# A change to a kernel

A Trainium2 kernel in raw Bass. Each change is traced through the code before it is run; then its result is given, and at the end why.

## The inputs

The reference program's inputs, by name, type and shape:

~~~text
x: float32 [32, 128, 128]
ctx_1024: float32 [32, 128, 128]
L0_xattn_Wq: float32 [128, 128]
L0_xattn_Wk: float32 [128, 128]
L0_xattn_Wv: float32 [128, 128]
L0_xattn_Wo: float32 [128, 128]
L0_ffn_norm_weight: float32 [128]
L0_ffn_router_w: float32 [8, 128]
L0_ffn_sw1: float32 [128, 512]
L0_ffn_sb1: float32 [512]
L0_ffn_sw2: float32 [512, 128]
L0_ffn_sb2: float32 [128]
L0_ffn_ew1: float32 [8, 128, 512]
L0_ffn_eb1: float32 [8, 512]
L0_ffn_ew2: float32 [8, 512, 128]
L0_ffn_eb2: float32 [8, 128]
L1_xattn_w_q: float32 [128, 128]
L1_xattn_w_k: float32 [128, 128]
L1_xattn_w_v: float32 [128, 128]
L1_xattn_w_o: float32 [128, 128]
L1_ffn_Wg: float32 [8, 128]
L1_ffn_ln_scale: float32 [8, 128]
L1_ffn_ln_bias: float32 [8, 128]
L1_ffn_W1: float32 [8, 128, 32]
L1_ffn_b1: float32 [8, 32]
L1_ffn_W2: float32 [8, 32, 128]
L1_ffn_b2: float32 [8, 128]
~~~

## The kernel

This version passes the check below. Parts that the changes do not touch are left out, as marked.

~~~python
from contextlib import ExitStack
import numpy as np
import concourse.bass as bass
from concourse import mybir
P = 128
B = 32
H, D = 16, 8
BLK = 8
GB = 4
G = B // GB
GT = GB * P
E0, HID = 8, 512
NE = E0 + 1
HB = HID // P
E1, H1 = 8, 32
NB1 = E1 * H1 // P
# ... lines 17 to 28 stand in the diff
CHUNK = 4
HALF = B // 2
HBLK = (2 * HALF * P + E0 * (P - 1)) // P
HCHUNK = -(-HBLK // CHUNK)
HSLOT = HCHUNK * CHUNK
# ... lines 34 to 36 left out
SCALE = float(1.0 / np.sqrt(np.float32(D)))
# ... lines 38 to 45 left out
def wait(eng, sem, value):
    if not (isinstance(value, int) and value <= 0):
        eng.wait_ge(sem, value)
def slot_of(k):
    return k // HBLK * HSLOT + k % HBLK
def chunk_blocks(c):
    first = c // HCHUNK * HBLK
# ... lines 53 to 55 left out
class Kernel:
# ... lines 57 to 62 left out
    def sem(self, name):
        self.open_sems.append(self.nc.alloc_semaphore(name=name))
        return self.open_sems[-1]
# ... lines 66 to 69 left out
    def sems(self, prefix, names):
        return {n: self.sem(f"{prefix}_{n}") for n in names.split()}
    def build(self):
        nc = self.nc
        with self.ctx:
# ... lines 75 to 91 left out
            self.xs = nc.dram_tensor("xs", (NSLOT * P, P), F32)
# ... lines 93 to 95 left out
            self.half = self.sb("half", [P, 8])
            self.zero = self.sb("zero", [P, 1])
            self.iota8 = self.sb("iota8", [P, 8])
            self.psum = self.ctx.enter_context(nc.psum_tensor("psum", [P, 8, 512], F32))
# ... lines 100 to 104 left out
    def consts(self):
        nc = self.nc
        done = self.const_done = nc.alloc_semaphore(name="const_done")
        ii = self.sb("iota_int", [P, 8], mybir.dt.int32)
        with nc.Block() as block:
            @block.gpsimd
            def _(pool):
                nc.gpsimd.memset(self.ident[:], 0.0).then_inc(done, 1)
                pool.wait_ge(done, 1)
                nc.gpsimd.affine_select(out=self.ident[:], in_=self.ident[:], compare_op=ALU.not_equal, fill=1.0,
                                        base=0, pattern=[[-1, P]], channel_multiplier=1).then_inc(done, 1)
                nc.gpsimd.iota(ii[:], pattern=[[1, 8]], base=0, channel_multiplier=0).then_inc(done, 1)
                pool.wait_ge(done, 3)
                nc.gpsimd.tensor_copy(self.ident16[:], self.ident[:]).then_inc(done, 1)
                nc.gpsimd.tensor_copy(self.iota8[:], ii[:]).then_inc(done, 1)
                nc.gpsimd.memset(self.half[:], -0.5).then_inc(done, 1)
                nc.gpsimd.memset(self.zero[:], 0.0).then_inc(done, 1)
                nc.gpsimd.memset(self.zeros[:], 0.0).then_inc(done, 1)
                nc.gpsimd.memset(self.slots[:], 0).then_inc(done, 1)
    def make_head_rows(self, pool, done, part):
        nc = self.nc
        if part == 0:
            nc.gpsimd.memset(self.head_rows[:], 0.0).then_inc(done, 1)
        pool.wait_ge(done, 1 + part)
        nc.gpsimd.affine_select(out=self.head_rows[:], in_=self.head_rows[:], compare_op=ALU.not_equal, fill=1.0,
                                base=-STACK_ROWS - BLK * part, pattern=[[-2 * BLK, 2], [-1, BLK], [0, P]],
                                channel_multiplier=1).then_inc(done, 1)
    def transpose_in(self, pe, bank, src, **kw):
        for j in range(GB):
            last = self.nc.tensor.transpose(self.psum[:, bank, j * P:(j + 1) * P], src[:, j * P:(j + 1) * P],
                                            self.ident[:])
        return last
    def attention(self, l):
        nc, ps = self.nc, self.psum
        rope = l == 0
        s = self.sems(f"a{l}", """w_in stats mv veps rstd xn xn_tr c_tr xT cT mm_q mm_k v_mm
            t1_q t2_q rot_q t1_k t2_k rot_k high_q high_k rest_q rest_k mid_q mid_k low_q low_k v_out
            zeroed head_rows head_cols p1 negmax nm_zero split_high split nm_tr nm_out
            p2 exps v_zero v_st pv u_out u_tr den y y_tr yT o_mm x_add routed0 routed""")
# ... lines 144 to 158 stand in the diff
            v_all = sb("v", [P, B, P])
            parts = [sb(f"{n}_parts", [P, 2, 3, GT], BF16) for n in "qk"]
            q_stack = sb("q_stack", [P, SLOTS, BLK * GT], BF16)
            k_stack = sb("k_stack", [P, 2, SLOTS, BLK * GT], BF16)
# ... lines 163 to 166 left out
            negmax = sb("negmax", [P, 2, 2, BLK])
            nm_cols = sb("nm_cols", [P, 2, P], BF16)
            nm_parts = nm_cols[:, :, STACK_ROWS:P].rearrange("p r (a n b) -> p r a n b", a=2, n=2)
# ... lines 170 to 177 left out
            t2 = [sb(f"t2_{n}", [P, GT]) for n in "qk"] if rope else None
            rot = [sb(f"rot_{n}", [P, GT]) for n in "qk"] if rope else None
            rest = [sb(f"rest_{n}", [P, GT]) for n in "qk"]
# ... lines 181 to 183 left out
            weights = ((w_q, w_qs), (w_k, w_ks))
            cos4 = self.rope_t[:, 0:1].to_broadcast([P, GB, P])
            sin4 = self.rope_t[:, 1:2].to_broadcast([P, GB, P])
            pt = self.temp[:].rearrange("p (r a) n -> p r (a n)", r=2).rearrange("p r (a b t) -> p r a b t", a=2, b=4)
            P1_BANK, P2_BANK, A_BANK, B_BANK, PV_BANK, TAIL_BANK = 0, 2, 4, 5, 6, 7
            nm_psum = ps[:, PV_BANK].bitcast(BF16)[:, 4 * P:5 * P]
            sums = ps[:, TAIL_BANK, 0:2 * P].rearrange("p (m c) -> p m c", c=32)[:, :, 0:V_COLS].rearrange(
                "p m (n d) -> p m n d", n=2)
            y_heads = y[:].rearrange("p (n m d) -> p m n d", n=2, m=BLK)
# ... lines 193 to 205 stand in the diff
                    def load_c(g):
                        wait(sp, s["c_tr"], g - 1)
                        sp.dma_start(four(self.c_in[:, g % 2]), self.ins["ctx"][:, bass.ts(g, GB)],
                                     ).then_inc(c_in[g % 2], 16)
                    if l == 0:
                        sp.dma_start(self.x[:, 0:GB], self.ins["x"][:, 0:GB]).then_inc(x_in[0], 16)
                    load_c(0)
                    sp.dma_start(self.attn_w[:], self.ins[f"attn_w{l}"]).then_inc(s["w_in"], 16)
                    if rope:
                        sp.dma_start(self.rope_t[:], self.ins["rope"]).then_inc(s["w_in"], 16)
                    load_c(1)
                    if l == 1:
                        self.ffn1_load(sp)
                    if l == 0:
# ... lines 220 to 253 stand in the diff
                def _(pool):
                    if l == 0:
                        for part in range(2):
                            self.make_head_rows(pool, s["head_rows"], part)
# ... lines 258 to 261 left out
                    for r in range(2):
                        nc.gpsimd.memset(v_heads[:, r, :, :, D:D + 1], 1.0).then_inc(s["v_st"], 1)
                    def gather(b):
                        wait(pool, s["routed"], b - HALF - YG + 1)
                        for n in range(2):
                            pool.indirect_dma_start(yg[:, b % YG, n], None, self.ys[:],
                                                    bass.IndirectOffsetOnAxis(self.slots[:, b, n:n + 1], 0),
                                                    ).then_inc(gathered[b % YG], 16)
                    def inverse_std(g):
# ... lines 271 to 273 left out
                        wait(pool, s["xn"], 2 * (g - 1))
                        nc.gpsimd.tensor_tensor(rstd[:, g % 2], veps[:, g % 2], self.half[:, 0:GB], ALU.pow).then_inc(s["rstd"], 1)
                    def rotate(w, g):
                        n = qk[w]
                        pool.wait_ge(s["t1_" + n], g + 1)
                        pool.wait_ge(s["t2_" + n], g + 1)
                        nc.gpsimd.tensor_tensor(rot[w][:], rot[w][:], t2[w][:], ALU.add).then_inc(s["rot_" + n], 1)
                    def remainder(w, g):
                        n = qk[w]
                        pool.wait_ge(s["high_" + n], g + 1)
                        wait(pool, s["low_" + n], g)
                        nc.gpsimd.tensor_tensor(rest[w][:], rot[w][:], parts[w][:, g % 2, 0], ALU.subtract,
                                                ).then_inc(s["rest_" + n], 1)
                    def low(w, g):
                        n = qk[w]
                        pool.wait_ge(s["mid_" + n], g + 1)
                        nc.gpsimd.tensor_tensor(parts[w][:, g % 2, 2], rest[w][:], parts[w][:, g % 2, 1], ALU.subtract,
                                                ).then_inc(s["low_" + n], 1)
                    def values(b):
                        pool.wait_ge(s["v_out"], b // GB + 1)
# ... lines 294 to 296 left out
                        nc.gpsimd.tensor_copy(v_heads[:, b % 2, :, :, 0:D],
                                              v_all[:, b].rearrange("p (n m d) -> p n m d", n=2, d=D),
                                              ).then_inc(s["v_st"], 1)
                    def split(b):
# ... lines 301 to 305 left out
                        nc.gpsimd.tensor_tensor(nm_parts[:, r, :, 1], negmax[:, r], nm_parts[:, r, :, 0],
                                                ALU.subtract).then_inc(s["split"], 1)
                    for t in range(FIRST, B + 2):
                        if 0 <= t - 1 < B:
# ... lines 310 to 326 stand in the diff
                            gather(t + GATHER)
                        if l == 1 and t == 0:
                            self.ffn1_weights_pool(pool)
                    if l == 1:
                        self.ffn1_pool(pool)
                @block.scalar
                def _(act):
                    def copy_c(g):
                        act.wait_ge(s["c_tr"], g + 1)
                        wait(act, s["v_mm"], g - 1)
                        wait(act, s["mm_k"], (2 if rope else 1) * (g - 1))
                        nc.scalar.activation(self.cT[:, g % 2], ps[:, B_BANK], ACT.Copy).then_inc(s["cT"], 1)
# ... lines 339 to 345 stand in the diff
                    def high(w, g):
# ... lines 347 to 355 stand in the diff
                        act.wait_ge(s["rest_" + n], g + 1)
                        nc.scalar.activation(parts[w][:, g % 2, 1], rest[w][:], ACT.Copy).then_inc(s["mid_" + n], 1)
                    def exp(unit, b):
                        n = 2 * b + unit
                        bank = p2_bank(b, unit)
                        act.wait_ge(s["p2"], n + 1)
# ... lines 362 to 365 left out
                    def copy_u(b):
                        act.wait_ge(s["pv"], 2 * b + 2)
                        wait(act, s["u_tr"], b)
                        nc.scalar.activation(u[:].rearrange("p a t -> p (a t)"), ps[:, PV_BANK, 0:2 * P], ACT.Copy,
                                             ).then_inc(s["u_out"], 1)
                    def copy_nm(b):
                        act.wait_ge(s["nm_tr"], b + 1)
                        wait(act, s["p2"], 2 * (b - SLOTS * GB) + 2)
                        rows = q_stack[STACK_ROWS:P, b // GB % SLOTS].rearrange(
                            "p (b j t) -> p b j t", b=BLK, j=GB)[:, :, b % GB]
                        nc.scalar.activation(rows, nm_psum[STACK_ROWS:P].unsqueeze(1).to_broadcast(
                            [MAX_ROWS, BLK, P]), ACT.Copy).then_inc(s["nm_out"], 1)
                    def copy_yT(b):
# ... lines 379 to 396 stand in the diff
                        if 0 <= t - 2 < B:
                            exp(0, t - 2)
                        if late and 0 <= t - 3 < B:
                            copy_u(t - 3)
                        if 0 <= t - 1 < B:
# ... lines 402 to 411 stand in the diff
                        if l == 0 and t >= 0 and t % GB == 1 and t < B:
                            rows = self.xs[:].rearrange("(c p) d -> p c d", p=P)
                            act.dma_start(rows[:, bass.ts(t // GB, n)], self.zeros[:].unsqueeze(1).to_broadcast([P, n, P]),
                                          ).then_inc(self.cleared_rows, 16)
                        if l == 1 and t == 4:
                            self.ffn1_weights_act(act)
                    if l == 1:
                        self.ffn1_act(act, B_BANK, A_BANK, P1_BANK, PV_BANK)
                @block.vector
                def _(dve):
                    def head_columns(slot):
                        if l == 0:
                            dve.wait_ge(s["head_rows"], 3)
                        for par in range(2):
                            rows = k_stack[STACK_ROWS:P, par, slot].rearrange("p (b j t) -> p b j t", b=BLK, j=GB)
                            nc.vector.tensor_copy(rows, self.head_rows[STACK_ROWS:P, par].unsqueeze(2).to_broadcast(
                                [P - STACK_ROWS, BLK, GB, P])).then_inc(s["zeroed"], 1)
                    def routed(b):
                        dve.wait_ge(gathered[b % YG], 32 * ((b - HALF) // YG + 1))
                        nc.vector.scalar_tensor_tensor(self.x[:, b], yg[:, b % YG, 0], self.gates[:, b, 0:1],
                                                       self.x[:, b], ALU.mult, ALU.add).then_inc(s["routed0"], 1)
                    def routed_second(b):
                        dve.wait_ge(s["routed0"], b - HALF + 1)
                        nc.vector.scalar_tensor_tensor(self.x[:, b], yg[:, b % YG, 1], self.gates[:, b, 1:2],
                                                       self.x[:, b], ALU.mult, ALU.add).then_inc(s["routed"], 1)
                    def statistics(g, j):
# ... lines 438 to 447 left out
                        wait(dve, s["xn"], 2 * (g - 1))
                        nc.vector.bn_aggr(mv[:, g % 2, j], bn[:, g % 2, j]).then_inc(s["mv"], 1)
                    def norm(g, half):
                        dve.wait_ge(s["mv"], GB * (g + 1))
                        dve.wait_ge(s["rstd"], g + 1)
                        wait(dve, s["xn_tr"], g)
                        for j in (2 * half, 2 * half + 1):
                            last = nc.vector.tensor_scalar(self.xn[:, j * P:(j + 1) * P], self.x[:, GB * g + j],
                                                           mv[:, g % 2, j, 0:1], rstd[:, g % 2, j:j + 1], ALU.subtract, ALU.mult)
                        last.then_inc(s["xn"], 1)
                    def rotate(w, g):
                        n = qk[w]
# ... lines 460 to 478 stand in the diff
                        if unit == 0:
                            wait(dve, s["split"], b - 1)
                        nc.vector.tensor_reduce(negmax[:, b % 2, :, 2 * unit:2 * unit + 2].rearrange("p n b -> p b n"),
                                                ps[:, P1_BANK + unit % 2].rearrange("p (b n t) -> p b n t", b=2, n=2),
# ... lines 483 to 487 left out
                    def normalise(b):
                        dve.wait_ge(s["u_tr"], b + 1)
                        nc.vector.reciprocal(rden[:], sums[:, :, :, D]).then_inc(s["den"], 1)
                        dve.wait_ge(s["den"], b + 1)
                        wait(dve, s["y_tr"], b)
# ... lines 493 to 517 stand in the diff
                            add_x(t - 4)
                        if 0 <= t < B:
                            maxima(t, 0)
                            maxima(t, 1)
                        if 0 <= t - 3 < B:
# ... lines 523 to 526 left out
                        if l == 1 and t == 0:
                            self.ffn1_weights_dve(dve, TAIL_BANK)
                        if l == 1 and t >= B:
                            if t - B < 2:
# ... lines 531 to 537 stand in the diff
                        self.ffn1_dve(dve, s["x_add"], A_BANK, P2_BANK, TAIL_BANK)
# ... lines 539 to 554 stand in the diff
                        pe.wait_ge(c_in[g % 2], 16 * (g // 2 + 1))
# ... lines 556 to 565 stand in the diff
                        for j in range(GB):
                            last = nc.tensor.matmul(ps[:, B_BANK, bass.ts(j, P)], self.cT[:, g % 2, bass.ts(j, P)], w_v,
                                                    start=True, stop=True)
                        last.then_inc(s["v_mm"], 1)
                    def q_cols(b, blk, rows):
                        c0 = blk * GT + b % GB * P
                        return q_stack[0:rows, b // GB % SLOTS, c0:c0 + P]
                    def k_cols(b, blk, rows, par):
                        c0 = blk * GT + b % GB * P
                        return k_stack[0:rows, par, b // GB % SLOTS, c0:c0 + P]
                    def p1(b, unit):
                        wait(pe, s["negmax"], 4 * b + unit - 1)
                        for j in range(2):
                            blk = 2 * unit + j
                            last = nc.tensor.matmul(ps[:, P1_BANK + unit % 2, 2 * j * P:2 * (j + 1) * P],
                                                    q_cols(b, blk, STACK_ROWS), k_cols(b, blk, STACK_ROWS, slice(0, 2)),
                                                    start=True, stop=True)
                        last.then_inc(s["p1"], 1)
                    def p2(b, half):
                        pe.wait_ge(s["nm_out"], b + 1)
# ... lines 586 to 592 stand in the diff
                            pe.wait_ge(s["exps"], 2 * b + half - 1)
                        for par in range(2):
                            for j in range(4):
                                blk = 4 * half + j
                                last = nc.tensor.matmul(ps[:, p2_bank(b, half) + par, bass.ts(j, P)],
                                                        k_cols(b, blk, P, par), q_cols(b, blk, P), start=True, stop=True)
                        last.then_inc(s["p2"], 1)
                    def pv(b, half):
                        if half == 0:
# ... lines 602 to 605 left out
                        pe.wait_ge(s["exps"], 2 * b + half + 1)
# ... lines 607 to 625 left out
                        wait(pe, s["x_add"], b)
                        for n in range(2):
                            last = nc.tensor.transpose(ps[:, TAIL_BANK, bass.ts(n, P)], u[:, n], self.ident[:])
                        last.then_inc(s["u_tr"], 1)
# ... lines 630 to 657 stand in the diff
                            pv(t - 3, 1)
                        if 0 <= t - 4 < B:
                            output(t - 4)
                        if 0 <= t < B:
                            if t % GB == 0:
                                slot, turns = ring(t // GB)
# ... lines 664 to 675 stand in the diff
                            transpose_u(t - 3)
                        if 0 <= t - 2 < B:
                            p2(t - 2, 1)
                        if 0 <= t < B:
# ... lines 680 to 687 left out
    def ffn0(self):
        nc, ps = self.nc, self.psum
# ... lines 690 to 694 left out
        gathered = [self.sem(f"f0_gathered{g}") for g in range(G // 2)]
        chunk_in = [self.sem(f"f0_chunk_in{r}") for r in range(CHUNKS_IN)]
        stored = [self.sem(f"f0_stored{r}") for r in range(CHUNKS_OUT)]
        experts_in = [self.sem(f"f0_experts_in{r}") for r in range(2)]
# ... lines 699 to 704 left out
        xn = self.x_norm
        xT, outT = self.temp[:, 0:2], self.temp[:, 2]
        with ExitStack() as local:
# ... lines 708 to 746 left out
            after = sb("after", [1, HSLOT, E0 - 1], BF16)
# ... lines 748 to 772 left out
            with nc.Block() as block:
                @block.sync
                def _(sp):
                    for dst, name in ((b1[:], "f0_b1"), (b2[:], "f0_b2"), (rw[:], "f0_rw"), (nw[:], "f0_nw")):
                        sp.dma_start(dst, self.ins[name]).then_inc(s["small_in"], 16)
                    sp.dma_start(b_src[NE * HB:], self.ins["f0_b2"]).then_inc(s["b2_rows"], 16)
                    for n, e in enumerate(order):
                        if n == 2:
                            sp.wait_ge(s["b_low"], 1)
                            for part in range(3):
                                sp.dma_start(s_rows[part:part + 1], b_parts[E0 * HB:NE * HB, part]).then_inc(s["s_rows"], 16)
                        if n >= 2:
                            sp.wait_ge(s["w_lo"], 2 * n - 2)
                        for k, name in enumerate(("f0_w1", "f0_w2")):
                            sp.dma_start(w_in[:, n % 2, k], self.ins[name][:, e]).then_inc(experts_in[n % 2], 16)
                        if n == 3:
                            sp.wait_ge(s["b_low"], 1)
                            sp.wait_ge(s["rows_zero"], 2)
# ... lines 791 to 795 left out
                    def load(c):
                        first, end = chunk_blocks(c)
                        r = c % CHUNKS_IN * CHUNK
                        sp.dma_start(chunks[:, r:r + end - first], xs_rows[:, first:end]).then_inc(chunk_in[c % CHUNKS_IN], 16)
                    for c in range(NCHUNK):
                        if c % HCHUNK == 0:
                            sp.wait_ge(self.scattered[c // HCHUNK], 16 * 2 * HALF)
# ... lines 803 to 805 left out
                        if c + CHUNKS_IN < NCHUNK:
                            if (c + CHUNKS_IN) // HCHUNK == 1:
                                sp.wait_ge(self.scattered[1], 16 * 2 * HALF)
                            sp.wait_ge(s["bx_tr"], chunk_blocks(c)[1])
                            load(c + CHUNKS_IN)
                        first, end = chunk_blocks(c)
                        r = c % CHUNKS_OUT * CHUNK
                        sp.wait_ge(s["by"], end)
                        sp.dma_start(ys_rows[:, first:end], y_out[:, r:r + end - first]).then_inc(stored[c % CHUNKS_OUT], 16)
                    for r in range(CHUNKS_OUT):
                        sp.wait_ge(stored[r], 16 * len(range(r, NCHUNK, CHUNKS_OUT)))
                @block.gpsimd
                def _(pool):
# ... lines 819 to 824 left out
                    def scales(g):
                        pool.wait_ge(s["mv"], g + 1)
                        nc.gpsimd.tensor_scalar(veps[:, bass.ts(g, GB)], mv[:, bass.ts(g, GB), 1], 1.0 + EPS_RMS,
                                                EPS_LN * EPS_RMS, ALU.mult, ALU.add).then_inc(s["veps"], 1)
# ... lines 829 to 835 left out
                    def scatter(b):
                        h = b // HALF
                        pool.wait_ge(s["slot"], h + 1)
# ... lines 839 to 863 left out
                    pool.wait_ge(s["xn"], G // 2)
# ... lines 865 to 872 left out
                    pool.wait_ge(s["xn"], G)
# ... lines 874 to 879 left out
                    for b in range(HALF):
                        pool.wait_ge(s["by"], HBLK + 3 + 3 * b // 2)
                        for n in range(2):
                            pool.indirect_dma_start(yg[n][:, b], None, self.ys[0:HBLK * P],
                                                    bass.IndirectOffsetOnAxis(self.slots[:, b, n:n + 1], 0),
                                                    ).then_inc(gathered[b // GB], 16)
                @block.scalar
                def _(act):
                    def copy_xT(g):
                        act.wait_ge(s["xn_tr"], g + 1)
                        wait(act, s["logit_mm"], g - 1)
                        wait(act, s["x_lo"], g - 1)
                        nc.scalar.activation(xT[:, g % 2], ps[:, XT_BANKS[g]], ACT.Copy, scale=nw[:, 0:1]
                                             ).then_inc(s["xT"], 1)
                        act.wait_ge(s["xT"], g + 1)
                        nc.scalar.activation(x_hi[:, g], xT[:, g % 2], ACT.Copy).then_inc(s["x_hi"], 1)
# ... lines 896 to 910 left out
                    nc.scalar.activation(b_src[0:NE * HB], ps[0:NE * HB, PFX_BANK, 0:P], ACT.Copy).then_inc(s["b1_out"], 1)
                    act.wait_ge(s["b2_tr"], 1)
                    nc.scalar.activation(b2s[:], ps[:, PFX_BANK, P + SH:P + SH + 1], ACT.Copy).then_inc(s["b2_out"], 1)
# ... lines 914 to 944 left out
                    for k in range(NBLK + 2):
# ... lines 946 to 959 left out
                        if 0 <= k - 2 < NBLK:
# ... lines 961 to 965 left out
                            nc.scalar.activation(h_hi[:, n % 2], ps[:, H_BANKS[n % 2]], ACT.Copy).then_inc(s["bh_hi"], 1)
                @block.vector
                def _(dve):
# ... lines 969 to 976 left out
                    def norm(g):
# ... lines 978 to 983 left out
                        last.then_inc(s["xn"], 1)
                    def split_weights(n, k):
                        dve.wait_ge(s["w_hi"], 2 * n + k + 1)
                        nc.vector.tensor_tensor(w_halves(order[n], k, 1), w_raw(n % 2, order[n], k),
                                                w_halves(order[n], k, 0), ALU.subtract).then_inc(s["w_lo"], 1)
                    def split_biases():
# ... lines 990 to 993 left out
                        nc.vector.tensor_tensor(b_rest[:], b_src[:], b_parts[:, 0], ALU.subtract).then_inc(s["b_rest"], 1)
# ... lines 995 to 1002 left out
                    def pick(h, n, src, m):
                        turn = 2 * h + n + 1
                        nc.vector.tensor_reduce(top[:, n, tiles[h]], src, AX, ALU.max).then_inc(s["top"], 1)
                        dve.wait_ge(s["top"], turn)
                        nc.vector.tensor_tensor(eq, src, over_e(top[:, n, tiles[h]]), ALU.is_equal).then_inc(s["eq"], 1)
                        dve.wait_ge(s["eq"], turn)
                        nc.vector.tensor_tensor(eq, eq, rank, ALU.mult).then_inc(s["rank"], 1)
# ... lines 1010 to 1039 left out
                    def places(h):
# ... lines 1041 to 1051 left out
                        nc.vector.tensor_tensor(pos, run, ps[:, PFX_BANK, n:2 * n], ALU.subtract).then_inc(s["pos"], 1)
                        dve.wait_ge(s["small"], small0 + 2)
                        nc.vector.tensor_tensor(cnt, cnt_end, cnt_start, ALU.subtract).then_inc(s["small"], 1)
# ... lines 1055 to 1060 left out
                        nc.vector.tensor_scalar(blocks, r, BIG, float(P), ALU.subtract, ALU.mult).then_inc(s["small"], 1)
# ... lines 1062 to 1068 left out
                        nc.vector.tensor_tensor(off, base, cnt_start, ALU.subtract).then_inc(s["small"], 1)
# ... lines 1070 to 1078 left out
                        for k, (m, tmp) in enumerate(((m0, eq), (m1, left))):
                            nc.vector.tensor_tensor(tmp, m[:, tiles[h]], pos_b, ALU.mult).then_inc(s["pos"], 1)
# ... lines 1081 to 1084 left out
                        nc.vector.tensor_copy(self.slots[:, tiles[h]], slotf[:, tiles[h]]).then_inc(s["slot"], 1)
# ... lines 1086 to 1093 left out
                    def low(g, hb):
                        dve.wait_ge(s["h_hi"], HB * g + hb + 1)
                        wait(dve, s["down"], HB * (g - 1) + hb + 1)
                        nc.vector.scalar_tensor_tensor(h_lo[:, hb], ps[:, UP_BANK + hb], 0.0, h_hi[:, hb].bitcast(F32),
                                                       ALU.max, ALU.subtract).then_inc(s["h_lo"], 1)
# ... lines 1099 to 1179 left out
                def _(pe):
# ... lines 1181 to 1199 left out
                    def exact(out, w_hi, w_lo, a_hi, a_lo, start, stop):
                        terms = ((w_hi, a_hi), (w_lo, a_hi), (w_hi, a_lo))
# ... lines 1202 to 1281 left out
                    def block_transpose(k):
                        slot = slot_of(k)
# ... lines 1284 to 1291 left out
                    def block_up(k):
                        slot = slot_of(k)
# ... lines 1294 to 1366 left out
        f.xT = sb("f1_xT", [P, 2, GT])
# ... lines 1368 to 1397 left out
        nc, ps, f = self.nc, self.psum, self.f1
# ... lines 1399 to 1412 left out
        nc, ps, f = self.nc, self.psum, self.f1
# ... lines 1414 to 1423 left out
        for part in range(3):
# ... lines 1425 to 1436 left out
        nc, ps, f = self.nc, self.psum, self.f1
# ... lines 1438 to 1489 left out
        nc, ps, f = self.nc, self.psum, self.f1
# ... lines 1491 to 1531 left out
    def ffn1_pe(self, pe, a, XT_BANK, GATE_BANK, UP_BANK, SPREAD_BANK, DOWN_BANK, BACK_BANK):
        nc, ps, f = self.nc, self.psum, self.f1
# ... lines 1534 to 1584 left out
        def back(g):
# ... lines 1586 to 1656 left out
~~~

## The check

Each version is built for the chip and then run in the instruction-level simulator with its race detector on. The run must end, and the outputs must be finite and agree with the reference within bounds. A version can fail by a data race, a semaphore race, a deadlock, NaN or inf, wrong values, a read of memory that it has not written, or a refusal by the build. The simulator fills memory that was never written with NaN and refuses most reads of bytes that still belong to an earlier tile.

## Change 1, to the kernel above

~~~diff
--- before.py
+++ after.py
@@ -17,12 +17,14 @@
 SLOTS = 3
 YG = 8
 WARM = 10
+WARM_FIRST = 6
 V_COLS = 2 * (D + 1)
 V_HALF = BLK * V_COLS + D + 1
 Q_TERMS = (0, 0, 0, 1, 1, 2)
-K_TERMS = (0, 1, 2, 0, 1, 0)
+K_TERMS = (1, 0, 2, 0, 1, 0)
 STACK_ROWS = 16 * len(Q_TERMS)
-STACKS = 3 * len(Q_TERMS)
+PARTS = 3
+STACKS = 3
 MAX_ROWS = 2 * 2 * BLK
 PARTS_C = 3
 CONSTS = 9
@@ -144,15 +146,18 @@
         x_in = [self.sem(f"a{l}_x_in{g}") for g in range(G)]
         c_in = [self.sem(f"a{l}_c_in{r}") for r in range(2)]
         stacked = [self.sem(f"a{l}_stacked{r}") for r in range(SLOTS)]
-        gathered = [self.sem(f"a{l}_gathered{r}") for r in range(YG)]
+        written = [[self.sem(f"a{l}_written_{n}{r}") for r in range(2)] for n in "qk"]
+        gathered = [self.sem(f"a{l}_gathered{r}") for r in range(YG if l == 1 else 0)]
         cleared = [self.sem(f"a{l}_cleared{r}") for r in range(SLOTS)]
-        C_AT, V_AT, K_AT, Q_AT, X_AT = (-4, -1, -2, 0, -2) if rope else (-4, -1, -2, 4, 2)
+        C_AT, V_AT, K_AT, Q_AT, X_AT = (0, 3, 2, 0, -2) if rope else (0, 3, 2, 4, 2)
+        K_LEAD, X_LEAD, Q_LEAD = (4, 0, 1) if rope else (4, 5, 5)
         STAT_AT, NORM_AT = (-9, -4) if rope else (-6, -1)
         HIGH_AT = (2, 2) if rope else (1, 1)
         MID_AT = (3, 3) if rope else (2, 2)
-        LATE = 20 if rope else 24
-        GATHER = 20
-        FIRST = -17
+        LATE = 22 if rope else 24
+        GATHER = 16
+        FIRST = -17 if rope else -20
+        rows = [nc.dram_tensor(f"a{l}_{n}_rows", (SLOTS, STACK_ROWS, BLK * GT), BF16) for n in "qk"]
         with ExitStack() as local:
             def sb(name, shape, dtype=F32):
                 return local.enter_context(nc.sbuf_tensor(f"a{l}_{name}", shape, dtype))
@@ -193,13 +198,36 @@
             qk = "qk"
             def four(ap):
                 return ap.rearrange("p (b t) -> p b t", b=GB)
-            def at(t, offset, first=0):
+            def at(t, offset, lead=0):
+                if t == offset - 2 * GB - lead:
+                    return 0
                 g, j = (t - offset) // GB + 2, (t - offset) % GB
-                return g if j == first and 0 <= g < G else None
+                return g if j == 0 and 0 < g < G else None
+            def product_bank(w, g, swapped):
+                if g == 0:
+                    return ((P1_BANK, P1_BANK + 1), (A_BANK, P2_BANK + 1))[w][swapped]
+                return A_BANK
+            def x_bank(g):
+                return P2_BANK if g == 0 else B_BANK
+            products = ((1, K_AT, K_LEAD), (0, Q_AT, Q_LEAD))
+            pieces = ((C_AT, K_LEAD), (V_AT, K_LEAD), (X_AT, X_LEAD))
             def p2_bank(b, half):
                 return A_BANK if b >= LATE and half == 1 else P2_BANK
             def ring(g):
                 return g % SLOTS, g // SLOTS + 1
+            def write_rows(queue, g, w, part):
+                slot = g % SLOTS
+                queue.wait_ge(s[("high_", "mid_", "low_")[part] + qk[w]], g + 1)
+                if part == 0:
+                    wait(queue, stacked[slot], 16 * STACKS * (g // SLOTS))
+                terms = [n for n, term in enumerate((Q_TERMS, K_TERMS)[w]) if term == part]
+                step = terms[1] - terms[0] if len(terms) > 1 else 1
+                n = STACK_ROWS // 2
+                for par in range(2):
+                    to = rows[w][slot, n * par:n * par + n].rearrange("(t d) (c n) -> (d c) t n", d=D, c=BLK)
+                    queue.dma_start(to[:, terms[0]:terms[-1] + 1:step],
+                                    parts[w][64 * par:64 * par + 64, g % 2, part].unsqueeze(1).to_broadcast(
+                                        [64, len(terms), GT])).then_inc(written[w][g % 2], 16)
             with nc.Block() as block:
                 @block.sync
                 def _(sp):
@@ -220,34 +248,31 @@
                         for g in range(1, G):
                             sp.dma_start(self.x[:, bass.ts(g, GB)], self.ins["x"][:, bass.ts(g, GB)],
                                          ).then_inc(x_in[g], 16)
-                    def stack(g, w, part):
+                    def read_rows(g, w):
                         slot = g % SLOTS
-                        sp.wait_ge(s[("high_", "mid_", "low_")[part] + qk[w]], g + 1)
-                        if part == 0 and w == 1:
+                        sp.wait_ge(written[w][g % 2], 16 * 2 * PARTS * (g // 2 + 1))
+                        wait(sp, s["p2"], 2 * GB * (g - SLOTS + 1))
+                        if w == 0:
+                            sp.dma_start(q_stack[0:STACK_ROWS, slot], rows[w][slot]).then_inc(stacked[slot], 16)
+                        else:
                             sp.wait_ge(cleared[slot], 1)
-                            wait(sp, s["p2"], 2 * GB * (g - SLOTS + 1))
-                        for t in range(len(Q_TERMS)):
-                            if (Q_TERMS, K_TERMS)[w][t] != part:
-                                continue
-                            src = parts[w][:, g % 2, part]
-                            if w == 0:
-                                sp.dma_start(q_stack[16 * t:16 * t + 16, slot], src).then_inc(stacked[slot], 16)
-                            else:
-                                for par in range(2):
-                                    r0 = 16 * t + 8 * par
-                                    sp.dma_start(k_stack[r0:r0 + 8, par, slot], src[64 * par:64 * par + 64],
-                                                 ).then_inc(stacked[slot], 16)
+                            n = STACK_ROWS // 2
+                            for par in range(2):
+                                sp.dma_start(k_stack[n * par:n * par + n, par, slot], rows[w][slot, n * par:n * par + n],
+                                             ).then_inc(stacked[slot], 16)
                     for g in range(G):
                         if g + 2 < G:
                             load_c(g + 2)
-                        if g == 0:
+                        for w in (0, 1) if rope and g else (1, 0):
+                            for part in range(PARTS):
+                                if (g, w) != (0, 0):
+                                    write_rows(sp, g, w, part)
+                            read_rows(g, w)
+                        if g == 1:
                             sp.wait_ge(s["zeroed"], 3)
                             for slot in range(1, SLOTS):
                                 sp.dma_start(k_stack[STACK_ROWS:P, :, slot], k_stack[STACK_ROWS:P, :, 0],
                                              ).then_inc(s["head_cols"], 16)
-                        for w in (1, 0):
-                            for part in range(3):
-                                stack(g, w, part)
                     if l == 1:
                         self.ffn1_store(sp)
                 @block.gpsimd
@@ -310,17 +335,17 @@
                             split(t - 1)
                         if 0 <= t - 2 < B:
                             values(t - 2)
-                        for w, offset in ((1, K_AT), (0, Q_AT)):
-                            g = at(t, offset + 1)
+                        for w, offset, lead in products:
+                            g = at(t, offset + 1, lead)
                             if rope and g is not None:
                                 rotate(w, g)
-                            g = at(t, offset + HIGH_AT[w])
+                            g = at(t, offset + HIGH_AT[w], lead)
                             if rope and g is not None:
                                 remainder(w, g)
-                            g = at(t, offset + MID_AT[w])
+                            g = at(t, offset + MID_AT[w], lead)
                             if g is not None:
                                 low(w, g)
-                        g = at(t, STAT_AT + 3)
+                        g = at(t, STAT_AT + 3, X_LEAD)
                         if g is not None:
                             inverse_std(g)
                         if l == 1 and HALF <= t + GATHER < B:
@@ -339,7 +364,7 @@
                     def copy_x(g):
                         act.wait_ge(s["xn_tr"], g + 1)
                         wait(act, s["mm_q"], (2 if rope else 1) * (g - 1))
-                        nc.scalar.activation(self.xT[:, g % 2], ps[:, B_BANK], ACT.Copy).then_inc(s["xT"], 1)
+                        nc.scalar.activation(self.xT[:, g % 2], ps[:, x_bank(g)], ACT.Copy).then_inc(s["xT"], 1)
                     def copy_v(g):
                         act.wait_ge(s["v_mm"], g + 1)
                         nc.scalar.activation(v_all[:, bass.ts(g, GB)], four(ps[:, B_BANK]), ACT.Copy).then_inc(s["v_out"], 1)
@@ -347,9 +372,8 @@
                         n = qk[w]
                         act.wait_ge(s[("rot_" if rope else "mm_") + n], g + 1)
                         if g >= 2:
-                            slot, turns = ring(g - 2)
-                            act.wait_ge(stacked[slot], 16 * STACKS * turns)
-                        nc.scalar.activation(parts[w][:, g % 2, 0], rot[w][:] if rope else ps[:, A_BANK],
+                            act.wait_ge(written[w][g % 2], 16 * 2 * PARTS * (g // 2))
+                        nc.scalar.activation(parts[w][:, g % 2, 0], rot[w][:] if rope else ps[:, product_bank(w, g, 0)],
                                              ACT.Copy).then_inc(s["high_" + n], 1)
                     def middle(w, g):
                         n = qk[w]
@@ -379,18 +403,24 @@
                         act.wait_ge(s["y_tr"], b + 1)
                         wait(act, s["o_mm"], b)
                         nc.scalar.activation(yT[:], ps[:, TAIL_BANK, 0:P], ACT.Copy).then_inc(s["yT"], 1)
-                    for slot in range(1, SLOTS):
+                    def clear(slot):
                         words = k_stack[0:STACK_ROWS, :, slot].bitcast(F32)
                         nc.scalar.activation(words, self.zero[0:STACK_ROWS].unsqueeze(1).to_broadcast(
                             [STACK_ROWS, 2, BLK * GT // 2]), ACT.Copy).then_inc(cleared[slot], 1)
+                    clear(0)
                     for t in range(FIRST, B + 3):
-                        for w, offset in ((1, K_AT), (0, Q_AT)):
-                            g = at(t, offset + HIGH_AT[w])
+                        for w, offset, lead in products:
+                            g = at(t, offset + HIGH_AT[w], lead)
                             if g is not None:
                                 high(w, g)
-                            g = at(t, offset + MID_AT[w])
+                            g = at(t, offset + MID_AT[w], lead)
                             if g is not None:
                                 middle(w, g)
+                        if at(t, Q_AT + HIGH_AT[0] + 1, Q_LEAD) == 0:
+                            write_rows(act, 0, 0, 0)
+                            write_rows(act, 0, 0, 1)
+                        if at(t, Q_AT + MID_AT[0] + 1, Q_LEAD) == 0:
+                            write_rows(act, 0, 0, 2)
                         late = t - 2 >= LATE
                         if not late and 0 <= t - 3 < B:
                             copy_u(t - 3)
@@ -402,10 +432,12 @@
                             copy_nm(t - 1)
                         if 0 <= t - 2 < B:
                             exp(1, t - 2)
-                        for piece, offset in ((copy_c, C_AT), (copy_v, V_AT), (copy_x, X_AT)):
-                            g = at(t, offset)
+                        for piece, (offset, lead) in zip((copy_c, copy_v, copy_x), pieces):
+                            g = at(t, offset, lead)
                             if g is not None:
                                 piece(g)
+                        if t == (-10 if rope else -5):
+                            clear(2)
                         if 0 <= t - 3 < B:
                             copy_yT(t - 3)
                         n = NSLOT * GB // B
@@ -460,19 +492,19 @@
                         dve.wait_ge(s["mm_" + n], 2 * g + 1)
                         wait(dve, s["high_" + n], g)
                         wait(dve, s["rest_" + n], g)
-                        nc.vector.tensor_tensor(four(rot[w][:]), four(ps[:, A_BANK]), cos4, ALU.mult,
+                        nc.vector.tensor_tensor(four(rot[w][:]), four(ps[:, product_bank(w, g, 0)]), cos4, ALU.mult,
                                                 ).then_inc(s["t1_" + n], 1)
                     def rotate_swapped(w, g):
                         n = qk[w]
                         dve.wait_ge(s["mm_" + n], 2 * g + 2)
                         wait(dve, s["rot_" + n], g)
-                        nc.vector.tensor_tensor(four(t2[w][:]), four(ps[:, A_BANK]), sin4, ALU.mult,
+                        nc.vector.tensor_tensor(four(t2[w][:]), four(ps[:, product_bank(w, g, 1)]), sin4, ALU.mult,
                                                 ).then_inc(s["t2_" + n], 1)
                     def remainder(w, g):
                         n = qk[w]
                         dve.wait_ge(s["high_" + n], g + 1)
                         wait(dve, s["low_" + n], g)
-                        nc.vector.tensor_tensor(rest[w][:], ps[:, A_BANK], parts[w][:, g % 2, 0], ALU.subtract,
+                        nc.vector.tensor_tensor(rest[w][:], ps[:, product_bank(w, g, 0)], parts[w][:, g % 2, 0], ALU.subtract,
                                                 ).then_inc(s["rest_" + n], 1)
                     def maxima(b, unit):
                         dve.wait_ge(s["p1"], 4 * b + unit + 1)
@@ -493,25 +525,28 @@
                         nc.vector.tensor_tensor(y_heads, sums[:, :, :, 0:D], rden[:].unsqueeze(3).to_broadcast([P, BLK, 2, D]),
                                                 ALU.mult).then_inc(s["y"], 1)
                     nc.vector.memset(ps[:, PV_BANK], 0.0).then_inc(s["zeroed"], 1)
-                    nc.vector.memset(k_stack[0:STACK_ROWS, :, 0].bitcast(F32), 0.0).then_inc(cleared[0], 1)
+                    def clear_second():
+                        nc.vector.memset(k_stack[0:STACK_ROWS, :, 1].bitcast(F32), 0.0).then_inc(cleared[1], 1)
+                    if rope:
+                        clear_second()
                     if rope:
                         dve.wait_ge(s["w_in"], 32)
                     if l == 1:
                         first_statistics, first_norm = self.ffn1_norms(dve, s["x_add"])
                     for t in range(FIRST, B + 4):
                         for j in range(GB):
-                            g = at(t, STAT_AT + j)
+                            g = at(t, STAT_AT + j, X_LEAD)
                             if g is not None:
                                 statistics(g, j)
                         for half in range(2):
-                            g = at(t, NORM_AT + half)
+                            g = at(t, NORM_AT + half, X_LEAD)
                             if g is not None:
                                 norm(g, half)
-                        for w, offset in ((1, K_AT), (0, Q_AT)):
-                            g = at(t, offset)
+                        for w, offset, lead in products:
+                            g = at(t, offset, lead)
                             if rope and g is not None:
                                 rotate(w, g)
-                            g = at(t, offset + 1)
+                            g = at(t, offset + 1, lead)
                             if g is not None:
                                 (rotate_swapped if rope else remainder)(w, g)
                         if 0 <= t - 4 < B:
@@ -531,7 +566,9 @@
                                 first_statistics(t - B)
                             if t - B >= 1 and t - B < 3:
                                 first_norm(t - B - 1)
-                        if t == -12:
+                        if t == -13 and not rope:
+                            clear_second()
+                        if t == -1:
                             head_columns(0)
                     if l == 1:
                         first_statistics(2)
@@ -539,16 +576,16 @@
                 @block.tensor
                 def _(pe):
                     def a_free(t):
-                        for w, offset in ((1, K_AT), (0, Q_AT)):
-                            g = at(t, offset)
-                            if g is not None:
+                        for w, offset, lead in products:
+                            g = at(t, offset, lead)
+                            if g is not None and product_bank(w, g, 0) == A_BANK:
                                 pe.wait_ge(s[("t1_" if rope else "rest_") + qk[w]], g + 1)
-                            g = at(t, offset + 1)
-                            if rope and g is not None:
+                            g = at(t, offset + 1, lead)
+                            if rope and g is not None and product_bank(w, g, 1) == A_BANK:
                                 pe.wait_ge(s["t2_" + qk[w]], g + 1)
                     def b_free(t):
-                        for done, offset in (("cT", C_AT), ("v_out", V_AT), ("xT", X_AT)):
-                            g = at(t, offset)
+                        for done, (offset, lead) in zip(("cT", "v_out", "xT"), pieces):
+                            g = at(t, offset, lead)
                             if g is not None:
                                 pe.wait_ge(s[done], g + 1)
                     def transpose_c(g):
@@ -556,10 +593,10 @@
                         self.transpose_in(pe, B_BANK, self.c_in[:, g % 2]).then_inc(s["c_tr"], 1)
                     def transpose_x(g):
                         pe.wait_ge(s["xn"], 2 * g + 2)
-                        self.transpose_in(pe, B_BANK, self.xn).then_inc(s["xn_tr"], 1)
+                        self.transpose_in(pe, x_bank(g), self.xn).then_inc(s["xn_tr"], 1)
                     def product(w, g, swapped):
                         pe.wait_ge(s[("xT", "cT")[w]], g + 1)
-                        nc.tensor.matmul(ps[:, A_BANK], weights[w][swapped], (self.xT, self.cT)[w][:, g % 2],
+                        nc.tensor.matmul(ps[:, product_bank(w, g, swapped)], weights[w][swapped], (self.xT, self.cT)[w][:, g % 2],
                                          start=True, stop=True).then_inc(s["mm_" + qk[w]], 1)
                     def product_v(g):
                         pe.wait_ge(s["cT"], g + 1)
@@ -586,7 +623,8 @@
                         if b < LATE or (b == LATE and half == 0):
                             wait(pe, s["exps"], 2 * b + half)
                         elif b == LATE:
-                            pe.wait_ge(s["t2_q" if rope else "rest_q"], G)
+                            for n in qk:
+                                pe.wait_ge(s[("t2_" if rope else "rest_") + n], G)
                             pe.wait_ge(s["xT"], G)
                             pe.wait_ge(s["v_out"], G)
                         else:
@@ -630,28 +668,36 @@
                     def transpose_y(b):
                         pe.wait_ge(s["y"], b + 1)
                         nc.tensor.transpose(ps[:, TAIL_BANK, 0:P], y[:], self.ident[:]).then_inc(s["y_tr"], 1)
+                    def projections(t):
+                        for w, offset, lead in products:
+                            for swapped in range(2 if rope else 1):
+                                g = at(t, offset + swapped, lead)
+                                if g == 0:
+                                    if swapped == 0:
+                                        for n in range(2 if rope else 1):
+                                            product(w, 0, n)
+                                elif g is not None:
+                                    for back in range(1, 2 * GB if g == 1 else GB):
+                                        a_free(t - back)
+                                    product(w, g, swapped)
                     for t in range(FIRST, B + 4):
                         if t == -12:
                             pe.wait_ge(s["w_in"], 32 if rope else 16)
                         if t < 0:
-                            for n in range(WARM):
+                            for n in range(WARM if t >= -12 else WARM_FIRST):
                                 nc.tensor.matmul(ps[:, TAIL_BANK, bass.ts(n % GB, P)], self.ident16[:], self.ident16[:],
                                                  start=True, stop=True)
-                        if l == 1 and t == 0:
+                        if l == 1 and t == 1:
                             self.ffn1_weights_pe(pe, TAIL_BANK)
-                        for w, offset in ((1, K_AT), (0, Q_AT)):
-                            for swapped in range(2 if rope else 1):
-                                g = at(t, offset + swapped)
-                                if g is not None:
-                                    for back in range(1, GB):
-                                        a_free(t - back)
-                                    product(w, g, swapped)
+                        if t != 0:
+                            projections(t)
                         late = t - 2 > LATE
                         if not late and 0 <= t - 3 < B:
                             pv(t - 3, 1)
                         if 0 <= t - 2 < B:
                             if t == 2:
                                 pe.wait_ge(s["zeroed"], 3)
+                            if t - 2 == GB:
                                 pe.wait_ge(s["head_cols"], 16 * (SLOTS - 1))
                             p2(t - 2, 0)
                         if late and 0 <= t - 3 < B:
@@ -664,12 +710,14 @@
                                 pe.wait_ge(stacked[slot], 16 * STACKS * turns)
                             p1(t, 0)
                             p1(t, 1)
+                        if t == 0:
+                            projections(t)
                         if 0 <= t - 1 < B:
                             transpose_nm(t - 1)
-                        for piece, offset in ((transpose_c, C_AT), (product_v, V_AT), (transpose_x, X_AT)):
-                            g = at(t, offset)
+                        for piece, (offset, lead) in zip((transpose_c, product_v, transpose_x), pieces):
+                            g = at(t, offset, lead)
                             if g is not None:
-                                for back in range(1, GB):
+                                for back in range(1, 2 * GB if g == 1 else GB):
                                     b_free(t - back)
                                 piece(g)
                         if 0 <= t - 3 < B:
~~~

### Trace

1. The hunks, in order.
- Constants: `K_TERMS` is reordered, `STACKS` goes from 18 to 3, and `PARTS` and `WARM_FIRST` are new.
- Names: `written[w][2]` semaphores, `gathered` empty for l=0, new offsets and leads, LATE, GATHER, FIRST, and DRAM tensors `rows`.
- Helpers: `at` with a lead, `product_bank`, `x_bank`, `write_rows`.
- Sync: stacks go through DRAM (`write_rows`, `read_rows`); `head_cols` moves to g=1.
- Pool: leads only.
- Scalar: `x_bank`, `high` waits on `written`, `clear(0)` and `clear(2)`, three `write_rows` calls.
- Vector: banks, `clear_second`, `head_columns` at t=-1.
- PE: `a_free`, `b_free`, product order at t=0, FFN weights at t=1, `head_cols` wait at b=4.

2. Terms and layout. The (Q,K) pairs are now (0,1),(0,0),(0,2),(1,0),(1,1),(2,0), the same set as before. K part 0 has terms 1,3,5 (step 2), part 1 has 0,4 (slice 0:5:4), part 2 has 2. Q has 0..2, then 3,4, then 5. The destination row is 48*par+8*t+d and the source partition is 64*par+8*d+c. Before, partition p went to row p//8 and block p%8 of a 16-row term, so only the row order moves. q_stack and k_stack share it, and k_stack's opposite parity stays zero. In `(d c)` the strides are 4096 and 512, and 8*512=4096, so they merge. The shape is [64, terms, 512] on both sides; the source repeats, which the Trainium skill's DMA page allows, and each destination element is named once.

3. Counts. Each (g,w) has 3 parts times 2 parities, 6 DMAs, 96; `16 * 2 * PARTS * (g // 2 + 1)` is 96 for g=0 and 192 for g=2. Every wait takes the full sum, as the DMA page requires. `stacked` gains one q read and two k reads, 48 per turn, equal to `16 * STACKS * turns`. For g=0, w=0 the six writes come from the scalar queue; `(g, w) != (0, 0)` excludes them on sync. Is any sum met by a later turn? g=2 writes follow `read_rows(0)`'s wait on the same queue, so no.

4. Reuse. `high(w,2)` waits `written[w][0]` at 96 before overwriting parts; `middle` and `low` follow it through `rest` and `mid`. DRAM slot 0 is rewritten at g=3 after `stacked[0]` reaches 48, both operands read. `read_rows` waits p2 at 8*(g-2), the last use by group g-3. The k path also waits `cleared[slot]`: slot 0 by scalar, slot 1 by Vector, slot 2 by scalar at t=-10 or -5.

5. Name scope. `rows = self.xs[:]...` makes `rows` local to the scalar block. Does `write_rows` then break? It is defined in `attention` and closes over that scope's list, so it does not.

6. Schedule, l=0. C0 at t=-12, K0 at -10, X0 at -10, Q0 and V0 at -9. X1 -6, C1 -4, Q1 -4/-3, K1 -2/-1, V1 -1, Q2 0. Norm for g=0 ends at -11, before X0. K high is at -8, K middle and Q high at -7, Q middle at -6. The scalar writes at -6 follow `middle` in the same trip; the third is at -5, after pool's `low` at -6. No wait points forward.

7. Schedule, l=1. Statistics -19..-16, inverse -16, norm -14/-13, C0 -12, X0 -11, K0 -10, Q0 and V0 -9. C1 -4, X1 and K1 -2, V1 -1, Q1 0. FIRST=-20 covers it.

8. A_BANK at g=1. l=0: Q1 at -4 looks back 1..7, to -11, and meets K0 at -10 through `t1_k`; K0's swapped product is in bank 3. l=1: K1 at -2 looks back only to -9, while K0 wrote A_BANK at -10. Is that an unguarded overwrite? K1 waits `cT` at 2, from `copy_c(1)` on scalar at -4. Scalar had earlier, at -8, run `middle(1,0)`, which waits `rest_k` at 1. That remainder read A_BANK and itself waited `high_k`. Both readers are therefore done: the gap is closed by `act.wait_ge(s["rest_" + n], g + 1)`.

9. B_BANK. l=0: V0 looks back to C0; X1 at -6 sees V0 at -9; C1 sees X1; X2 at -2 sees C1; V1 sees X2. l=1: C1 at -4 sees V0 at -9 and X1 sees C1; V1 sees X1; C2 at 0 sees V1. Later groups cycle within 4 trips, inside a look-back of 3.

10. Borrowed banks. X0 uses bank 2, Q0 banks 0 and 1, K0 swapped bank 3. `p1(0,0)` has no negmax wait for b=0. Could it overwrite Q0 under a reader? It waits `stacked[0]` at 48, which needs `low_q`, hence `rest_q`, `high_q` and, with rope, both t1 and t2. `p2(0,0)` in banks 2 and 3 comes after `nm_out` and so after p1. No reader remains, and the PSUM page's bank collision cannot occur there.

11. Order at t=0. PE now runs p1(0,0), p1(0,1), then `projections(0)`. Vector's `rotate(0,2)` precedes maxima in l=0 and needs that product; p1(0,1) needs negmax 0, so PE reaches it. `ffn1_weights_pe` moves to t=1 while Vector enters its half at t=0 after `maxima(t, 0)` and `maxima(t, 1)`. Lines 523 to 526 and the helper bodies are left out; the remaining maxima of t=0 cannot be placed from print. The visible PE work at t=0 needs only earlier Vector work, and p1(0,3)'s wait is for negmax 2, met by the two printed maxima. On the printed waits PE reaches t=1.

12. TAIL_BANK after that. PE's `transpose_u(0)` is at t=3. By then p1(1,·) has waited for Vector's t=1 maxima, behind the weights block, so the bank is not taken under it.

13. The tail. l=0: K7 is at 22/23 and V7 at 23; p2(22,1) at t=24 uses banks 4 and 5 and waits `t2_q`, `t2_k`, `xT`, `v_out` all at 8. The added k wait is needed, since K is now last. l=1: Q7 at 24, remainder 25, p2(24,1) at t=26 waits both rest counts.

14. Head columns. The source slot is complete at `zeroed` 3 (one PV memset, two copies at t=-1). Sync copies to slots 1 and 2; b=0..3 use slot 0, and p2(4,0) waits `head_cols` 32. p1 reads only rows 0..95, so nothing reads slots 1 or 2 early.

15. Sync progress. In rope order q precedes k. For g, q's read waits p2 of batch 4g-9, PE t=4g-7. k parts are ready at 4g-3 and p1 needs them at 4g. `high(1,g+2)` is at 4g+4, later than that write. `load_c(4)` sits after `zeroed`, Vector t=-1, and is needed at t=8. No cycle.

16. Gathers. With GATHER=16, b=16 is fetched at t=0 and statistics(4,0) falls at t=2. gather(24) at t=8 needs `routed` 1. The call sites of `routed` are left out; the printed counts leave two trips of slack. l=0 never calls `gather`, so `gather` does not index its empty list.

17. Weighing. No certain fault was met. The riskiest access is K1 over K0 in A_BANK at l=1, closed indirectly by `middle`'s `rest_k` wait ahead of `copy_c(1)`. The unseen parts are the FFN weight helpers, the `routed` call sites and the builder's handling of the new DRAM pattern. The forecast is a pass.

Verdict before the run: it passes the check (chance of passing: 80 in 100).

### Result

The version passed the check. It also gave the right result on a Trainium2 chip.

## Why change 1 passed

A near version failed with a data race:

~~~text
PsumBankConflict: PSUM bank conflict (core 0): PE WRITE(psum) and the earlier Activation READ(psum) both use PSUM bank 5, partitions 0-31, and nothing orders them: the earlier instruction is Activation instruction #549 and engine PE is only synchronized with Activation instructions through #547.
Prior Instruction I-15414 : ACT Activation wait:S[a1_v_mm]>=1 out=[dt.float32@a1_v_set:[[4096, 128], [1, 512]]] in=[dt.float32@psum_set+2560:[[4096, 128], [1, 512]], 0, 1, 0] func=ActivationFunctionType.Copy  update:S[a1_v_out]++1
[cut]
~~~

From that version to this one:

~~~diff
--- before.py
+++ after.py
@@ -227,6 +227,6 @@
                     to = rows[w][slot, n * par:n * par + n].rearrange("(t d) (c n) -> (d c) t n", d=D, c=BLK)
                     queue.dma_start(to[:, terms[0]:terms[-1] + 1:step],
-                                 parts[w][64 * par:64 * par + 64, g % 2, part].unsqueeze(1).to_broadcast(
-                                     [64, len(terms), GT])).then_inc(written[w][g % 2], 16)
+                                    parts[w][64 * par:64 * par + 64, g % 2, part].unsqueeze(1).to_broadcast(
+                                        [64, len(terms), GT])).then_inc(written[w][g % 2], 16)
             with nc.Block() as block:
                 @block.sync
@@ -624,5 +624,6 @@
                             wait(pe, s["exps"], 2 * b + half)
                         elif b == LATE:
-                            pe.wait_ge(s["t2_q" if rope else "rest_q"], G)
+                            for n in qk:
+                                pe.wait_ge(s[("t2_" if rope else "rest_") + n], G)
                             pe.wait_ge(s["xT"], G)
                             pe.wait_ge(s["v_out"], G)
@@ -717,5 +718,5 @@
                             g = at(t, offset, lead)
                             if g is not None:
-                                for back in range(1, GB):
+                                for back in range(1, 2 * GB if g == 1 else GB):
                                     b_free(t - back)
                                 piece(g)
~~~

The easiest place to break is layer 1's reuse of `B_BANK` (bank 5) by group 1. With `K_LEAD` 4, `product_v(0)` runs at t=-9, and `copy_v(0)` drains bank 5 on the scalar engine. The next PE piece in that bank is `transpose_c(1)` at t=-4. `b_free` guards a piece only for the trips it is asked about. `range(1, 2 * GB if g == 1 else GB)` covers t=-5 to -11, so it meets V0 and issues `pe.wait_ge(s["v_out"], 1)`.

The near version has `range(1, GB)` there: t=-5 to -7, and V0 is missed. Its message names bank 5, the scalar read waiting `S[a1_v_mm]>=1` and updating `a1_v_out`, which is `copy_v(0)`. The PE instruction is not printed; it is likely `transpose_c(1)`.

Layer 0 escapes: there `transpose_x(1)` at t=-6 already reaches t=-9 with three trips back. The deciding rule, that different engines' accesses to one bank and quadrant need an order, is in the message, and the skill's PSUM page calls two such accesses at the same time a collision. That the near version would collide on a chip was not run.

The trace in hindsight. The forecast was right. Step 9 decided it: "C1 at -4 sees V0 at -9" is true only through the widened look-back, -5 to -11, which the step did not quote; step 17 ranked the `A_BANK` reuse above it. One sentence of step 13 is false: "The added k wait is needed". In layer 0, PE runs `p1(24,0)` before `p2(22,1)`, and its wait for `negmax` 95 needs Vector's maxima of t=23, which come after `rotate_swapped(1,7)` on the same engine. In layer 1 the `rest_q` wait at 8 comes from a Vector instruction later than K7's remainder. The near version lacks the k wait too, and its message names bank 5 in layer 1 instead. The recount agrees: six writes make 96, three reads make 48, and `K1` at t=-2 reaches back to -9, with `K0` at -10 covered by the `rest_k` wait ahead of `copy_c(1)`. Steps 11 and 16 rested partly on left-out lines (the remaining maxima, the `routed` calls, the weight helpers). The pass settles, for the check and for the chip's result, the DRAM write pattern of step 2 and the progress doubts of steps 11 and 16.

To carry over. When a software pipeline moves only its first group earlier, recompute for each layer how many trips lie between PE's last use of a shared PSUM bank and its next write, and check that the look-back producing the waits spans that gap or that another wait covers the readers.
